# A change to a kernel

A Trainium2 kernel in raw Bass. Each change is traced through the code before it is run; then its result is given, and at the end why.

## The inputs

The reference program's inputs, by name, type and shape:

~~~text
x: float32 [4, 256, 128]
itok_B_0_15: int32 [4]
itok_B_6_14: int32 [4]
L0_cond_down_W: float32 [32, 128]
L0_cond_down_b: float32 [32]
L0_cond_up_W: float32 [128, 32]
L0_cond_up_b: float32 [128]
L0_cond_expert_W: float32 [16, 32, 32]
L0_cond_expert_b: float32 [16, 32]
L0_cond_domain_emb: float32 [16, 32]
L0_cond_ln_gamma: float32 [128]
L0_cond_ln_beta: float32 [128]
L1_cond_ln_g: float32 [128]
L1_cond_ln_b: float32 [128]
L1_cond_subj_emb: float32 [32, 64]
L1_cond_hyp_w1: float32 [64, 128]
L1_cond_hyp_b1: float32 [128]
L1_cond_hyp_w2: float32 [128, 128]
L1_cond_hyp_b2: float32 [128]
L1_cond_sty_w1: float32 [128, 64]
L1_cond_sty_b1: float32 [64]
L1_cond_sty_w2: float32 [64, 256]
L1_cond_sty_b2: float32 [256]
L1_cond_router_w: float32 [128, 8]
L1_cond_exp_w1: float32 [8, 128, 512]
L1_cond_exp_b1: float32 [8, 512]
L1_cond_exp_w2: float32 [8, 512, 128]
L1_cond_exp_b2: float32 [8, 128]
~~~

## The kernel

This version passes the check below. Parts that the changes do not touch are left out, as marked.

~~~python
from contextlib import ExitStack
import numpy as np
import concourse.bass as bass
from concourse import mybir
F32 = mybir.dt.float32
F32R = mybir.dt.float32r
BF16 = mybir.dt.bfloat16
I32 = mybir.dt.int32
ALU = mybir.AluOpType
ACT = mybir.ActivationFunctionType
AX = mybir.AxisListType.X
P = 128
B, S, D = 4, 256, 128
N = B * S
T = S // P
J = B * T
HALVES = 2
HN = N // HALVES
HB = B // HALVES
HJ = J // HALVES
A, DOMAINS = 32, 16
E, FF = 8, 512
FC = FF // P
SUBJ, SE, SH, SC = 32, 64, 128, 64
UNITS = HALVES * FC
RING = 4
LEAD = 3
PRE_ORDER = [(0, 0), (1, 0), (0, 1), (1, 1), (2, 0), (2, 1)]
WARM_LOAD, WARM_NORM = 10, (5, 6, 3, 2)
FEATURE_ROOT = 4
PRE_BLOCKS, PRE_UNITS = len(PRE_ORDER), len(PRE_ORDER) * FC
BLOCKS = PRE_ORDER + [(e, h) for e in range(3, E) for h in range(HALVES)]
N_BLOCKS, N_UNITS = len(BLOCKS), len(BLOCKS) * FC
W_RING = 6
POOL_UNITS = ()
LN_EPS, IN_EPS = 1e-5, 1e-8
C_B1, C_B2 = 0, E * UNITS
C_LNG, C_LNB, C_HB1, C_HB2, C_SB1, C_SBG, C_SBB, C_DB = range(C_B2 + E, C_B2 + E + 8)
COLS = C_DB + 1
AUG = A + 1
GROUPS = A + 2
SLOT = 64
def kind_of(q):
    if q in POOL_UNITS:
        return "pool"
    if q >= 12 and q % FC == FC - 1:
        return "mixed"
    return "psum"
def units_of(q, *kinds):
    return sum(kind_of(i) in kinds for i in range(q + 1))
class Packed:
    def __init__(self, **widths):
        self.at, self.width = {}, 0
        for name, width in widths.items():
            self.at[name] = (self.width, self.width + width)
            self.width += width
    def of(self, tile, name, rows=P):
        a, b = self.at[name]
        return tile[0:rows, a:b]
EARLY = Packed(down=A, cols=COLS, up=D, up_b=D)
STYLE = Packed(subj=SE, hyp1=SH, hyp2=SH, sty1=SC, sty2=2 * D, router=E)
class Count:
    def __init__(self):
        self.n = 0
    def add(self, k=1):
        self.n += k
        return k
def adapter_moe(nc, xT, ids, tables, early, style, ln_row, w_all, out):
    ctx = ExitStack()
    with ctx:
        def sb(name, shape, dt=F32):
            return ctx.enter_context(nc.sbuf_tensor(name, shape, dt))
        def sem(name):
            return ctx.enter_context(nc.semaphore(name))
# ... lines 75 to 131 left out
        gate_all = sb("gate_all", [P, E, N])
        w_raw = sb("w_raw", [P, E, 2 * FF])
        w_high = sb("w_high", [P, W_RING, 2 * FF], F32R)
        w_low = sb("w_low", [P, W_RING, 2 * FF], F32R)
# ... lines 136 to 142 left out
        out_sb = z
        scratch = nc.dram_tensor("gate_scratch", [E, N], F32, kind="Internal").ap()
        bank = [ctx.enter_context(nc.psum_tensor(f"bank{i}", [P, 512], F32)) for i in range(8)]
        hid_ps = bank[0:RING]
        y_ps = bank[4:6]
        misc = bank[6:8]
        sum_last = [misc[1], bank[0]]
        sum_ps = [bank[i][:, 0:T * D].rearrange("p (t d) -> p t d", d=D) for i in (0, 1, 6, 7)]
        down_ps = bank[2:4]
        up_eff_ps = bank[4][:, 0:HALVES * D]
        zT_ps = [bank[i][:, 0:S] for i in (4, 5, 6, 7)]
        se_ps, hyp1_ps, hyp2_ps, sty1_ps, gam_ps, bet_ps = (
            bank[5][0:r, c:c + B] for r, c in ((SE, 0), (SH, 8), (SH, 16), (SC, 24), (P, 32), (P, 40)))
        logit_ps = misc[0][:, S:S + J * E].rearrange("p (j e) -> p j e", e=E)
        cols = EARLY.of(early_sb, "cols")
        def col(c, rows=P):
            return cols[0:rows, c:c + 1]
        x_loaded = [sem(f"x_loaded{h}") for h in range(HALVES)]
        ids_loaded, tables_loaded, early_loaded = sem("ids_loaded"), sem("tables_loaded"), sem("early_loaded")
        style_loaded, ln0_loaded = sem("style_loaded"), sem("ln0_loaded")
        w_loaded = [sem("w0_loaded"), sem("w1_loaded"), sem("w_loaded")]
        pool_steps = sem("pool_steps")
        busy_ready = sem("busy_ready")
        ident_ready, masks_ready, ones_ready = sem("ident_ready"), sem("masks_ready"), sem("ones_ready")
        vec_steps = sem("vec_steps")
        onehots_ready = sem("onehots_ready")
        w_diag_ready, up_eff_in_psum, up_eff_ready = sem("w_diag_ready"), sem("up_eff_in_psum"), sem("up_eff_ready")
        down_in_psum, gelu_ready, sum_in_psum = sem("down_in_psum"), sem("gelu_ready"), sem("sum_in_psum")
        style_in_psum, style_ready = sem("style_in_psum"), sem("style_ready")
        gamma_beta_ready = sem("gamma_beta_ready")
        soft_in, soft_exp, soft_ln = sem("soft_in"), sem("soft_exp"), sem("soft_ln")
        centred, sum_taken = sem("centred"), sem("sum_taken")
        var_ready, std_ready = sem("var_ready"), sem("std_ready")
        z_affine, z_ready, zT_in_psum = sem("z_affine"), sem("z_ready"), sem("zT_in_psum")
        z_odd_ready = sem("z_odd_ready")
        scale_ready, affine_ready, h_ready = sem("scale_ready"), sem("affine_ready"), sem("h_ready")
        h_even_rounded, h_odd_rounded, h_odd_full = sem("h_even_rounded"), sem("h_odd_rounded"), sem("h_odd_full")
        logits_in_psum, logits_shifted, exps_ready = sem("logits_in_psum"), sem("logits_shifted"), sem("exps_ready")
        gates_ready, gates_T_in_psum, gates_T_ready = sem("gates_ready"), sem("gates_T_in_psum"), sem("gates_T_ready")
        gates_stored = sem("gates_stored")
        gate_loaded = [sem(f"gate{e}_loaded") for e in range(5)]
        w_high_ready, w_low_ready = sem("w_high_ready"), sem("w_low_ready")
        w_high_loaded = [sem(f"w_high{e}_loaded") for e in range(E)]
        hid_in_psum = sem("hid_in_psum")
        relu_steps = sem("relu_steps")
# ... lines 188 to 190 left out
        y_taken, y_added = sem("y_taken"), sem("y_added")
        y_gated_ready, first_added = sem("y_gated_ready"), sem("first_added")
        eps_ready = sem("eps_ready")
        yT_in_psum, out_ready, out_stored = sem("yT_in_psum"), sem("out_ready"), sem("out_stored")
        out_dram = out.rearrange("b (t p) d -> p (b t) d", p=P)
        block = ctx.enter_context(nc.Block())
        def quarter(q):
            return slice(q * 256, (q + 1) * 256)
        def relu_high(q):
            return relu_both(q) - (kind_of(q) == "psum")
        def relu_both(q):
            return 2 * units_of(q, "pool", "psum") + units_of(q, "mixed")
        def low_ready(q):
            if kind_of(q) == "pool":
                return low_pool, units_of(q, "pool")
            return low_vector, units_of(q, "psum", "mixed")
        def b1_col(q):
            e, h = BLOCKS[q // FC]
            return C_B1 + e * UNITS + h * FC + q % FC
        def b2_col(k):
            return col(C_B2 + BLOCKS[k][0])
        @block.sync
        def _(sp):
            sp.dma_start(ids_i[:, :], ids).then_inc(ids_loaded, 16)
            sp.dma_start(xT_sb[:, 0:HN], xT[:, 0:HN]).then_inc(x_loaded[0], 16)
            sp.dma_start(style_sb[:, :], style).then_inc(style_loaded, 16)
            sp.dma_start(ln0_sb[:, :, :], ln_row.rearrange("a b d -> a (b d)")[0, :].partition_broadcast(P)
                         ).then_inc(ln0_loaded, 16)
            for e in range(2):
                sp.dma_start(w_raw[:, e, :], w_all[:, e, :]).then_inc(w_loaded[e], 16)
            sp.wait_ge(w_high_loaded[1], 16)
            sp.dma_start(w_raw[:, 2:E, :], w_all[:, 2:E, :]).then_inc(w_loaded[2], 16)
            sp.wait_ge(gates_T_ready, 1)
            sp.dma_start(scratch.rearrange("e (j p) -> (e j) p", p=P), gates_T[:, :]).then_inc(gates_stored, 16)
            sp.wait_ge(gates_stored, 16)
            for first, end in ((3, 4), (0, 1), (1, 2), (2, 3), (4, E)):
                sp.dma_start(gate_all[:, first:end, :],
                             scratch[first:end, :].rearrange("e n -> (e n)").partition_broadcast(P)
                             ).then_inc(gate_loaded[first], 16)
            for b, samples in ((0, HB), (HB, 1), (HB + 1, 1)):
                sp.wait_ge(out_ready, b + samples)
                js = slice(b * T, (b + samples) * T)
                sp.dma_start(out_dram[:, js, :], out_sb[:, js, :]).then_inc(out_stored, 16)
            sp.wait_ge(out_stored, 16 * 3)
        @block.gpsimd
        def _(pool):
            steps = Count()
            def split_low(e, q):
                pool.wait_ge(w_loaded[min(e, 2)], 16)
                if e == 0:
                    pool.wait_ge(w_high_ready, q + 1)
                else:
                    pool.wait_ge(w_high_loaded[e], 16)
                nc.gpsimd.tensor_tensor(w_low[:, e % W_RING, quarter(q)], w_raw[:, e, quarter(q)],
                                        w_high[:, e % W_RING, quarter(q)].bitcast(F32), ALU.subtract
                                        ).then_inc(w_low_ready, 1)
            def add_block(k):
                h = BLOCKS[k][1]
                pool.wait_ge(y_taken, k + 1)
                if k - PRE_BLOCKS >= HALVES:
                    pool.wait_ge(y_added, k - PRE_BLOCKS - 1)
                nc.gpsimd.tensor_tensor(y_sum[:, h, :], y_sum[:, h, :], y_part[:, h, :], ALU.add).then_inc(y_added, 1)
            nc.gpsimd.memset(ident[:, :], 0.0).then_inc(pool_steps, steps.add())
            nc.gpsimd.iota(domain_no[:, :], pattern=[[1, DOMAINS]], base=0, channel_multiplier=0,
                           allow_small_or_imprecise_dtypes=True).then_inc(masks_ready, 1)
            pool.wait_ge(pool_steps, steps.n)
            nc.gpsimd.affine_select(out=ident[:, :], in_=ident[:, :], compare_op=ALU.not_equal, fill=1.0,
                                    base=0, pattern=[[-1, P]], channel_multiplier=1).then_inc(ident_ready, 1)
            nc.gpsimd.iota(lane[:, :], pattern=[[0, 1]], base=0, channel_multiplier=1,
# ... lines 260 to 268 left out
            nc.gpsimd.iota(rank[:, :], pattern=[[-1, E]], base=E, channel_multiplier=0,
                           allow_small_or_imprecise_dtypes=True).then_inc(masks_ready, 1)
            def split_hidden(q):
                slot = q % RING
                pool.wait_ge(relu_steps, relu_both(q))
                nc.gpsimd.tensor_tensor(hid_low[:, slot, :], hid_full[:, slot, :], hid_high[:, slot, :].bitcast(F32),
                                        ALU.subtract).then_inc(low_pool, 1)
            def gate_block(k):
                e, h = PRE_ORDER[k]
                pool.wait_ge(gate_loaded[e], 16)
                pool.wait_ge(y_taken, k + 1)
                gate = gate_all[:, e, h * HN:(h + 1) * HN]
                if e == 0:
                    nc.gpsimd.tensor_tensor(y_sum[:, h, :], y_raw[:, k, :], gate, ALU.mult).then_inc(first_added, 1)
                else:
                    pool.wait_ge(first_added, k)
                    nc.gpsimd.tensor_tensor(y_gated[:, :], y_raw[:, k, :], gate, ALU.mult).then_inc(y_gated_ready, 1)
            def add_gated(k):
                e, h = PRE_ORDER[k]
                pool.wait_ge(first_added, k)
                pool.wait_ge(y_gated_ready, sum(i > 0 for i, _ in PRE_ORDER[:k + 1]))
                nc.gpsimd.tensor_tensor(y_sum[:, h, :], y_sum[:, h, :], y_gated[:, :], ALU.add).then_inc(first_added, 1)
            def normalise(b):
                pool.wait_ge(z_affine, b + 1)
                for j in range(b * T, (b + 1) * T):
                    nc.gpsimd.tensor_scalar(z[:, j, :], x1[:, j, :], rstd[:, 1, j:j + 1], z_shift[:, j:j + 1],
                                            ALU.mult, ALU.add).then_inc(z_ready, 1)
            def load_high(e):
                if e >= W_RING:
                    pool.wait_ge(down_done, FC * (1 + max(k for k, (i, _) in enumerate(BLOCKS) if i == e - W_RING)))
                pool.dma_start(w_high[:, e % W_RING, :], w_all[:, e, :]).then_inc(w_high_loaded[e], 16)
            def split_lows(e, quarters=range(4)):
                for q in quarters:
                    split_low(e, q)
            pool.wait_ge(early_loaded, 16)
            load_high(1)
            split_lows(0)
            normalise(0)
            split_lows(1, (0, 1))
            load_high(2)
            load_high(3)
            pool.wait_ge(affine_ready, HB)
            split_lows(1, (2, 3))
            load_high(4)
            load_high(5)
            normalise(2)
            for q in POOL_UNITS:
                split_hidden(q)
            pool.wait_ge(affine_ready, B)
            split_lows(2)
            split_lows(3)
            load_high(6)
            load_high(7)
            gate_block(0)
            gate_block(1)
            add_gated(1)
            split_lows(4, (0, 1))
            gate_block(2)
            split_lows(4, (2, 3))
            gate_block(3)
            add_gated(3)
            pool.wait_ge(first_added, 4)
            add_block(6)
            split_lows(5, (0, 1))
            add_block(7)
            split_lows(5, (2, 3))
            gate_block(4)
            add_block(8)
            split_lows(6, (0, 1))
            pool.wait_ge(y_added, 3)
            add_gated(4)
            add_block(9)
            split_lows(6, (2, 3))
            gate_block(5)
            pool.wait_ge(first_added, 5)
            add_block(10)
            pool.wait_ge(y_added, 4)
            add_gated(5)
            split_lows(7)
            pool.wait_ge(first_added, 6)
            for k in range(11, N_BLOCKS - 1):
                add_block(k)
        @block.scalar
        def _(act):
            ac = nc.scalar.activation
            act.dma_start(tables_sb[:, :, :], tables).then_inc(tables_loaded, 16)
            act.dma_start(early_sb[:, :], early).then_inc(early_loaded, 16)
            act.dma_start(xT_sb[:, HN:N], xT[:, HN:N]).then_inc(x_loaded[1], 16)
            nc.scalar.preload_act_table(ACT.Gelu)
            act.wait_ge(early_loaded, 16)
            for b in range(B):
                rows = slice((b % HB) * SLOT, (b % HB) * SLOT + A)
                act.wait_ge(down_in_psum, b + 1)
                ac(hidden[rows, b // HB, :], down_ps[b // HB][rows, 0:S], ACT.Gelu,
                   bias=cols[rows, C_DB:C_DB + 1]).then_inc(gelu_ready, 1)
            nc.scalar.preload_act_table(ACT.Sqrt)
            roots = Count()
            def root(dst, src, scale, bias):
                roots.add()
                act.wait_ge(var_ready, roots.n)
                ac(dst, src, ACT.Sqrt, scale=scale, bias=bias).then_inc(std_ready, 1)
            def token_root(k, js):
                root(std[:, k, js], mv[:, k, js, 1], 1.0, eps[:, 0:1])
            def feature_root(h):
                bs = slice(h * HB, (h + 1) * HB)
                root(t_std[:, bs], t_mv[:, bs, 1], g2[:, 0:1], eps[:, 1:2])
            def tiles(b, n=1):
                return slice(b * T, (b + n) * T)
            def softplus():
                nc.scalar.preload_act_table_set("natural_log_exp_and_others")
                act.wait_ge(soft_in, 1)
                ac(soft[:, 1, :], soft[:, 0, :], ACT.Exp).then_inc(soft_exp, 1)
                act.wait_ge(soft_exp, 1)
                ac(soft[:, 2, :], soft[:, 1, :], ACT.Ln, bias=1.0).then_inc(soft_ln, 1)
                nc.scalar.preload_act_table(ACT.Sqrt)
            def round_h(h):
                b = h * HB
                act.wait_ge(scale_ready, h + 1)
                act.wait_ge(affine_ready, b + 1)
                ac(h_high[:, b, :], zT_ps[b], ACT.Identity, bias=shift_T[:, b:b + 1],
                   scale=scale_T[:, b:b + 1]).then_inc(h_even_rounded, 1)
                b += 1
                act.wait_ge(h_odd_rounded, h + 1)
                ac(h_full[:, b, :], zT_ps[b], ACT.Identity, bias=shift_T[:, b:b + 1],
                   scale=scale_T[:, b:b + 1]).then_inc(h_odd_full, 1)
            def round_first_weights():
                act.wait_ge(w_loaded[0], 16)
                for q in range(4):
                    ac(w_high[:, 0, quarter(q)], w_raw[:, 0, quarter(q)], ACT.Copy).then_inc(w_high_ready, 1)
            def relu_unit(q, between=lambda: None):
                slot = q % RING
                bias = col(b1_col(q))
                act.wait_ge(hid_in_psum, q + 1)
                if kind_of(q) == "pool":
                    ac(hid_full[:, slot, :], hid_ps[slot][:, :], ACT.Relu, bias=bias).then_inc(relu_steps, 1)
                    between()
                    ac(hid_high[:, slot, :], hid_ps[slot][:, :], ACT.Relu, bias=bias).then_inc(relu_steps, 1)
                else:
                    ac(hid_high[:, slot, :], hid_ps[slot][:, :], ACT.Relu, bias=bias).then_inc(relu_steps, 1)
                    between()
                    if kind_of(q) == "psum":
                        ac(hid_ps[slot][:, :], hid_ps[slot][:, :], ACT.Relu, bias=bias).then_inc(relu_steps, 1)
            act.wait_ge(eps_ready, 1)
            token_root(0, tiles(0, 2))
            round_first_weights()
            act.wait_ge(style_in_psum, 4)
            ac(sty1_T[:, :], sty1_ps, ACT.Relu, bias=col(C_SB1, SC)).then_inc(style_ready, 1)
            act.wait_ge(style_in_psum, 6)
            ac(gamma_raw[:, :], gam_ps, ACT.Identity, bias=col(C_SBG)).then_inc(gamma_beta_ready, 1)
            ac(beta_T[:, :], bet_ps, ACT.Identity, bias=col(C_SBB)).then_inc(gamma_beta_ready, 1)
            token_root(1, tiles(0))
            token_root(1, tiles(1))
            softplus()
            feature_root(0)
            round_h(0)
            token_root(0, tiles(2, 2))
            relu_unit(0)
            relu_unit(1, between=lambda: token_root(1, tiles(2)))
            relu_unit(2, between=lambda: token_root(1, tiles(3)))
            relu_unit(3)
            relu_unit(4)
            feature_root(1)
            relu_unit(5)
            round_h(1)
            for q in range(6, 11):
                relu_unit(q)
                if q == 8:
                    nc.scalar.preload_act_table(ACT.Exp)
            act.wait_ge(logits_shifted, 1)
            ac(gt[:, 1, :, :], gt[:, 0, :, :], ACT.Exp).then_inc(exps_ready, 1)
            for q in range(11, N_UNITS):
                relu_unit(q)
                if q == 18:
                    act.wait_ge(gates_T_in_psum, 1)
                    ac(gates_T[:, :], misc[1][0:E * J, 0:P], ACT.Copy).then_inc(gates_T_ready, 1)
        @block.tensor
        def _(pe):
            mm = nc.tensor.matmul
            def down(b):
                if b % HB == 0:
                    pe.wait_ge(x_loaded[b // HB], 16)
                row = (b % HB) * SLOT
                mm(down_ps[b // HB][row:row + A, 0:S], EARLY.of(early_sb, "down"), xT_sb[:, b * S:(b + 1) * S],
                   start=True, stop=True, tile_position=(0, row)).then_inc(down_in_psum, 1)
            def residual(b):
                for t in range(T):
                    mm(sum_ps[b][:, t, :], xT_sb[:, (b * T + t) * P:(b * T + t + 1) * P], ident[:, :],
                       start=(t == 0), stop=False, skip_group_check=True)
            def up(b):
                pe.wait_ge(gelu_ready, b + 1)
                row = (b % HB) * SLOT
                for t in range(T):
                    last = mm(sum_ps[b][:, t, :], hidden[row:row + AUG, b // HB, t * P:(t + 1) * P],
                              up_eff[row:row + AUG, b // HB, :], start=False, stop=True, skip_group_check=True)
                last.then_inc(sum_in_psum, 1)
            def transpose_z(b):
                if b % HB == HB - 1:
                    pe.wait_ge(z_odd_ready, b // HB + 1)
                else:
                    pe.wait_ge(z_ready, T * (b // HB + 1))
                for t in range(T):
                    last = nc.tensor.transpose(zT_ps[b][:, t * P:(t + 1) * P], z[:, b * T + t, :], ident[:, :])
                last.then_inc(zT_in_psum, 1)
            def router(h):
                for j in range(h * HJ, (h + 1) * HJ):
                    last = mm(logit_ps[:, j, :], h_full[:, j // T, (j % T) * P:(j % T + 1) * P],
                              STYLE.of(style_sb, "router"), start=True, stop=True, skip_group_check=True)
                last.then_inc(logits_in_psum, 1)
            def high_pair(ps, e, w, moving_high, first):
                mm(ps, w_low[:, e % W_RING, w], moving_high, start=first, stop=False)
                mm(ps, w_high[:, e % W_RING, w], moving_high, start=False, stop=False)
            def half_of(t, h):
                return t[:, h * HB:(h + 1) * HB, :].rearrange("p b s -> p (b s)")
            def first_highs(q):
                e, h = BLOCKS[q // FC]
                c = q % FC
                if c in (0, 2):
                    pe.wait_ge(w_low_ready, 4 * e + c // 2 + 1)
                high_pair(hid_ps[q % RING][:, :], e, slice(c * P, (c + 1) * P), half_of(h_high, h), True)
            def first_low(q):
                e, h = BLOCKS[q // FC]
                c = q % FC
                mm(hid_ps[q % RING][:, :], w_high[:, e % W_RING, c * P:(c + 1) * P], half_of(h_low, h),
                   start=False, stop=True).then_inc(hid_in_psum, 1)
            def first_product(q):
                first_highs(q)
                first_low(q)
            def second_product(q, between=lambda: None):
                k, c, slot = q // FC, q % FC, q % RING
                e = BLOCKS[k][0]
                if c in (0, 2):
                    pe.wait_ge(w_low_ready, 4 * e + 2 + c // 2 + 1)
                pe.wait_ge(relu_steps, relu_high(q))
                if c == 0 and k >= 2:
                    pe.wait_ge(y_taken, k - 1)
                ps, w = y_ps[k % 2][:, :], slice(FF + c * P, FF + (c + 1) * P)
                high_pair(ps, e, w, hid_high[:, slot, :], c == 0)
                between()
                pe.wait_ge(*low_ready(q))
                mm(ps, w_high[:, e % W_RING, w], hid_low[:, slot, :], start=False, stop=c == FC - 1).then_inc(down_done, 1)
            def warm(n, ps, columns=HN):
                for _ in range(n):
                    mm(ps[:, 0:columns], busy[:, :], busy[:, :].unsqueeze(1).broadcast_to([P, columns // P, P]),
                       start=True, stop=True)
# ... lines 513 to 548 left out
            sty2 = STYLE.of(style_sb, "sty2", SC)
            mm(gam_ps, sty2[:, 0:D], sty1_T[:, :], start=True, stop=True).then_inc(style_in_psum, 1)
            mm(bet_ps, sty2[:, D:2 * D], sty1_T[:, :], start=True, stop=True).then_inc(style_in_psum, 1)
            warm(WARM_NORM[0], bank[3])
            transpose_z(0)
            pe.wait_ge(soft_in, 1)
            transpose_z(1)
            warm(WARM_NORM[1], bank[3])
            pe.wait_ge(std_ready, FEATURE_ROOT)
            warm(WARM_NORM[2], bank[3], S)
            pe.wait_ge(affine_ready, HB)
            warm(WARM_NORM[3], bank[3], S)
            pe.wait_ge(h_even_rounded, 1)
            pe.wait_ge(h_odd_rounded, 1)
            for q in range(3):
                first_highs(q)
            pe.wait_ge(h_ready, 1)
            for q in range(3):
                first_low(q)
            first_product(3)
            pe.wait_ge(sum_taken, T * HB + T)
            router(0)
            second_product(0)
            first_product(4)
            second_product(1, between=lambda: transpose_z(2))
            first_product(5)
            transpose_z(3)
            second_product(2)
            for q in range(6, 8):
                first_product(q)
                second_product(q - LEAD)
            def first_highs_8():
                pe.wait_ge(h_even_rounded, HALVES)
                pe.wait_ge(h_odd_rounded, HALVES)
                first_highs(8)
            second_product(8 - LEAD, between=first_highs_8)
            pe.wait_ge(h_ready, HALVES)
            first_low(8)
            router(1)
            for q in range(9, N_UNITS):
                first_product(q)
                if q == 18:
                    pe.wait_ge(gates_ready, 1)
                    nc.tensor.transpose(misc[1][0:E * J, 0:P], gates[:, :, :].rearrange("p e j -> p (e j)"),
                                        ident[:, :]).then_inc(gates_T_in_psum, 1)
                second_product(q - LEAD)
            for q in range(N_UNITS - LEAD, N_UNITS):
                second_product(q)
            pe.wait_ge(gates_T_ready, 1)
            pe.wait_ge(y_added, N_BLOCKS - 1 - PRE_BLOCKS)
            for j in range(HJ):
                last = nc.tensor.transpose(misc[0][:, j * P:(j + 1) * P], y_sum[:, 0, j * P:(j + 1) * P], ident[:, :])
            last.then_inc(yT_in_psum, 1)
            pe.wait_ge(first_added, PRE_BLOCKS)
            for b in range(HB, B):
                for t in range(T):
                    j = (b - HB) * T + t
                    mm(sum_last[b - HB][:, t * P:(t + 1) * P], y_sum[:, 1, j * P:(j + 1) * P], ident[:, :],
                       start=(t == 0), stop=False, skip_group_check=True)
            for b in range(HB, B):
                pe.wait_ge(y_taken, N_BLOCKS - 1 + b - HB + 1)
                for t in range(T):
# ... lines 611 to 615 left out
        def _(ve):
            v = nc.vector
            steps = Count()
            def own():
                ve.wait_ge(vec_steps, steps.n)
# ... lines 621 to 628 left out
            ve.wait_ge(ids_loaded, 16)
            v.tensor_scalar(dom[:, 1:2], ids_i[:, 0:1], 0.0, float(DOMAINS - 1), ALU.max, ALU.min
                            ).then_inc(vec_steps, steps.add())
            v.tensor_scalar(dom[:, 0:1], ids_i[:, 0:1], 0.0, None, ALU.is_ge).then_inc(vec_steps, steps.add())
# ... lines 633 to 658 left out
            own()
            v.tensor_scalar(subj[:, 2, :], subj[:, 1, :], 0.0, float(SUBJ - 1), ALU.max, ALU.min
                            ).then_inc(vec_steps, steps.add())
            own()
# ... lines 663 to 669 left out
            def style_step(k):
                ve.wait_ge(style_in_psum, k + 1)
                if k == 0:
                    v.tensor_copy(se_T[:, :], se_ps).then_inc(style_ready, 1)
                elif k == 1:
                    v.tensor_scalar(hyp1_T[:, :], hyp1_ps, col(C_HB1), 0.0, ALU.add, ALU.max).then_inc(style_ready, 1)
                else:
                    v.tensor_scalar(hyp2_T[:, :], hyp2_ps, col(C_HB2), None, ALU.add).then_inc(style_ready, 1)
            def minus_abs():
                ve.wait_ge(gamma_beta_ready, 2)
                v.scalar_tensor_tensor(soft[:, 0, :], gamma_raw[:, :], -1.0, gamma_raw[:, :], ALU.mult, ALU.min
                                       ).then_inc(soft_in, 1)
            def softplus(k):
# ... lines 683 to 697 left out
            def after(stage):
                ve.wait_ge(vec_steps, mark[stage])
            def ask(key):
                asked.add()
                root_of[key] = asked.n
            def tiles(b, n=1):
                return range(b * T, (b + n) * T)
            def token_stats(k, b, src):
                for j in tiles(b):
                    v.bn_stats(stats[:, k, j, :], src(j)).then_inc(vec_steps, steps.add())
                mark["stats", k, b] = steps.n
            def token_mv(k, b, n=1):
                for i in range(n * T):
                    token_mv_step(k, b, n, i)
            def token_mv_step(k, b, n, i):
                j = b * T + i
                after(("stats", k, j // T))
                last = v.bn_aggr(mv[:, k, j, :], stats[:, k, j, :])
                if i < n * T - 1:
                    last.then_inc(vec_steps, steps.add())
                else:
                    ask(("token", k, b))
                    last.then_inc(var_ready, 1)
            def sum_stats(b):
                ve.wait_ge(sum_in_psum, b + 1)
                token_stats(0, b, lambda j: sum_ps[b][:, j % T, :])
            def sum_rstd(h):
                js = slice(h * HJ, (h + 1) * HJ)
                ve.wait_ge(std_ready, root_of["token", 0, h * HB])
                v.reciprocal(rstd[:, 0, js], std[:, 0, js]).then_inc(vec_steps, steps.add())
                mark["sum_rstd", h] = steps.n
            def centre(b):
                ve.wait_ge(var_ready, root_of["token", 0, b // HB * HB])
                for j in tiles(b):
                    v.scalar_tensor_tensor(sum_ps[b][:, j % T, :], sum_ps[b][:, j % T, :], mv[:, 0, j, 0:1],
                                           ln0_sb[:, 0, :], ALU.subtract, ALU.mult).then_inc(centred, 1)
            def adapter_out(b):
                after(("sum_rstd", b // HB))
                for j in tiles(b):
                    ve.wait_ge(centred, j + 1)
                    v.scalar_tensor_tensor(x1[:, j, :], sum_ps[b][:, j % T, :], rstd[:, 0, j:j + 1], ln0_sb[:, 1, :],
                                           ALU.mult, ALU.add).then_inc(sum_taken, 1)
            def x1_stats(b, between=None):
                ve.wait_ge(sum_taken, (b + 1) * T)
                for j in tiles(b):
                    v.bn_stats(stats[:, 1, j, :], x1[:, j, :]).then_inc(vec_steps, steps.add())
                    if between is not None and j == b * T:
                        between()
                mark["stats", 1, b] = steps.n
            def x1_rstd(b):
                js = slice(b * T, (b + 1) * T)
                ve.wait_ge(std_ready, root_of["token", 1, b])
                v.reciprocal(rstd[:, 1, js], std[:, 1, js]).then_inc(vec_steps, steps.add())
                mark["x1_rstd", b] = steps.n
            def x1_shift(b):
                js = slice(b * T, (b + 1) * T)
                after(("x1_rstd", b))
                v.scalar_tensor_tensor(z_shift[:, js], mv[:, 1, js, 0], -1.0, rstd[:, 1, js], ALU.mult, ALU.mult
                                       ).then_inc(z_affine, 1)
            def feature_stats(b):
                ve.wait_ge(zT_in_psum, b + 1)
                v.bn_stats(t_stats[:, b, :], zT_ps[b]).then_inc(vec_steps, steps.add())
                mark["f_stats", b] = steps.n
            def feature_mv(h):
                for b in range(h * HB, (h + 1) * HB):
                    after(("f_stats", b))
                    last = v.bn_aggr(t_mv[:, b, :], t_stats[:, b, :])
                    if b % HB < HB - 1:
                        last.then_inc(vec_steps, steps.add())
                last.then_inc(var_ready, 1)
                ask(("feature", h))
            def normalise(b):
                ve.wait_ge(z_affine, b + 1)
                for j in tiles(b):
                    last = v.tensor_scalar(z[:, j, :], x1[:, j, :], rstd[:, 1, j:j + 1], z_shift[:, j:j + 1],
                                           ALU.mult, ALU.add)
                    if j % T < T - 1:
                        last.then_inc(vec_steps, steps.add())
                last.then_inc(z_odd_ready, 1)
            def feature_affine(h, between=lambda k: None):
                bs = slice(h * HB, (h + 1) * HB)
                ve.wait_ge(var_ready, root_of["feature", h])
                v.tensor_scalar(t_off[:, bs], t_mv[:, bs, 0], col(C_LNG), col(C_LNB), ALU.mult, ALU.add
                                ).then_inc(vec_steps, steps.add())
                mark["f_mean", h] = steps.n
                between(0)
                after(("f_mean", h))
                v.tensor_scalar(t_off[:, bs], t_off[:, bs], -1.0, col(C_LNB), ALU.mult, ALU.add
                                ).then_inc(vec_steps, steps.add())
                mark["f_off", h] = steps.n
                between(1)
                after(("f_off", h))
                v.tensor_tensor(t_gain[:, bs], t_off[:, bs], gamma_T[:, bs], ALU.mult).then_inc(vec_steps, steps.add())
                mark["f_gain", h] = steps.n
                ve.wait_ge(std_ready, root_of["feature", h])
                v.reciprocal(t_rstd[:, bs], t_std[:, bs]).then_inc(vec_steps, steps.add())
                mark["f_rstd", h] = steps.n
                between(2)
                after(("f_gain", h))
                after(("f_rstd", h))
                v.tensor_tensor(scale_T[:, bs], gamma_g[:, bs], t_rstd[:, bs], ALU.mult).then_inc(scale_ready, 1)
                for b in range(h * HB, (h + 1) * HB):
                    v.scalar_tensor_tensor(shift_T[:, b:b + 1], t_gain[:, b:b + 1], t_rstd[:, b:b + 1],
                                           beta_T[:, b:b + 1], ALU.mult, ALU.add).then_inc(affine_ready, 1)
            def round_h(h):
                b = h * HB + 1
                ve.wait_ge(scale_ready, h + 1)
                ve.wait_ge(affine_ready, (h + 1) * HB)
                v.tensor_scalar(h_high[:, b, :], zT_ps[b], scale_T[:, b:b + 1], shift_T[:, b:b + 1], ALU.mult, ALU.add
                                ).then_inc(h_odd_rounded, 1)
            def full_h(h):
                b = h * HB
                ve.wait_ge(h_even_rounded, h + 1)
                v.tensor_scalar(h_full[:, b, :], zT_ps[b], scale_T[:, b:b + 1], shift_T[:, b:b + 1], ALU.mult, ALU.add
                                ).then_inc(vec_steps, steps.add())
                mark["h_full", h] = steps.n
            def low_h(h):
                after(("h_full", h))
                b = h * HB
                v.tensor_tensor(h_low[:, b, :], h_full[:, b, :], h_high[:, b, :].bitcast(F32), ALU.subtract
                                ).then_inc(vec_steps, steps.add())
                b += 1
                ve.wait_ge(h_odd_full, h + 1)
                ve.wait_ge(h_odd_rounded, h + 1)
                v.tensor_tensor(h_low[:, b, :], h_full[:, b, :], h_high[:, b, :].bitcast(F32), ALU.subtract
                                ).then_inc(h_ready, 1)
            def split_unit(q):
                slot, kind = q % RING, kind_of(q)
                if kind == "pool":
                    return
                low, high, ps = hid_low[:, slot, :], hid_high[:, slot, :], hid_ps[slot][:, :]
                if kind == "psum":
                    ve.wait_ge(relu_steps, relu_both(q))
                    v.tensor_tensor(low, ps, high.bitcast(F32), ALU.subtract).then_inc(low_vector, 1)
                    return
                ve.wait_ge(relu_steps, relu_high(q))
                v.tensor_scalar(ps, ps, col(b1_col(q)), 0.0, ALU.add, ALU.max).then_inc(vector_relu, 1)
                ve.wait_ge(vector_relu, units_of(q, "mixed"))
                v.tensor_tensor(low, ps, high.bitcast(F32), ALU.subtract).then_inc(low_vector, 1)
            def take_pre(k):
                ve.wait_ge(down_done, FC * (k + 1))
                v.tensor_scalar(y_raw[:, k, :], y_ps[k % 2][:, :], b2_col(k), None, ALU.add).then_inc(y_taken, 1)
            def take_block(k):
                e, h = BLOCKS[k]
                ve.wait_ge(down_done, FC * (k + 1))
                if h == 0:
                    ve.wait_ge(gate_loaded[min(e, 4)], 16)
                if k - PRE_BLOCKS >= HALVES:
                    ve.wait_ge(y_added, k - PRE_BLOCKS - 1)
                v.scalar_tensor_tensor(y_part[:, h, :], y_ps[k % 2][:, :], b2_col(k),
                                       gate_all[:, e, h * HN:(h + 1) * HN], ALU.add, ALU.mult).then_inc(y_taken, 1)
# ... lines 849 to 851 left out
            style_step(1)
            token_mv(0, 0, HB)
            style_step(2)
            ve.wait_ge(ln0_loaded, 16)
# ... lines 856 to 858 left out
            centre(1)
            x1_stats(0)
            adapter_out(1)
            token_mv(1, 0)
            x1_stats(1)
            minus_abs()
            token_mv(1, 1)
            x1_rstd(0)
            x1_shift(0)
            x1_rstd(1)
            sum_stats(2)
            x1_shift(1)
            normalise(1)
            sum_stats(3)
            softplus(0)
            feature_stats(0)
            feature_stats(1)
            softplus(1)
            feature_mv(0)
            softplus(2)
            feature_affine(0, between=lambda k: token_mv_step(0, HB, HB, k))
            token_mv_step(0, HB, HB, 3)
            round_h(0)
            full_h(0)
            low_h(0)
            sum_rstd(1)
            centre(2)
            adapter_out(2)
            x1_stats(2)
            centre(3)
            token_mv(1, 2)
            split_unit(0)
            adapter_out(3)
            x1_rstd(2)
            x1_stats(3, between=lambda: x1_shift(2))
            token_mv(1, 3)
            split_unit(1)
            x1_rstd(3)
            x1_shift(3)
            normalise(3)
            split_unit(2)
            feature_stats(2)
            feature_stats(3)
            feature_mv(1)
            split_unit(3)
            split_unit(4)
            feature_affine(1)
            round_h(1)
            full_h(1)
            low_h(1)
            for q in range(5, 8):
                split_unit(q)
            take_pre(0)
            def bc(a):
                return a.unsqueeze(2).broadcast_to([P, J, E])
            rank_b = rank[:, :].unsqueeze(1).broadcast_to([P, J, E])
            def g_shift():
                ve.wait_ge(logits_in_psum, HALVES)
                v.tensor_reduce(gs[:, 0, :], logit_ps, AX, ALU.max).then_inc(vec_steps, steps.add())
                own()
                v.tensor_tensor(gt[:, 0, :, :], logit_ps, bc(gs[:, 0, :]), ALU.subtract).then_inc(logits_shifted, 1)
            def g_first():
                ve.wait_ge(logits_shifted, 1)
                v.scalar_tensor_tensor(gt[:, 2, :, :], gt[:, 0, :, :], 0.0, rank_b, ALU.is_equal, ALU.mult
                                       ).then_inc(vec_steps, steps.add())
                own()
                v.tensor_reduce(gs[:, 1, :], gt[:, 2, :, :], AX, ALU.max).then_inc(vec_steps, steps.add())
                own()
                v.tensor_tensor(gt[:, 3, :, :], rank_b, bc(gs[:, 1, :]), ALU.is_equal).then_inc(vec_steps, steps.add())
            def g_second():
                ve.wait_ge(exps_ready, 1)
                own()
                v.scalar_tensor_tensor(gt[:, 4, :, :], gt[:, 3, :, :], -2.0, gt[:, 1, :, :], ALU.mult, ALU.add
                                       ).then_inc(vec_steps, steps.add())
                v.tensor_reduce(gs[:, 2, :], gt[:, 1, :, :], AX, ALU.max).then_inc(vec_steps, steps.add())
                own()
                v.tensor_reduce(gs[:, 3, :], gt[:, 4, :, :], AX, ALU.max).then_inc(vec_steps, steps.add())
                own()
                v.tensor_tensor(gt[:, 5, :, :], gt[:, 4, :, :], bc(gs[:, 3, :]), ALU.is_equal).then_inc(vec_steps, steps.add())
                v.tensor_tensor(gs[:, 4, :], gs[:, 2, :], gs[:, 3, :], ALU.add).then_inc(vec_steps, steps.add())
                own()
                v.tensor_tensor(gt[:, 5, :, :], gt[:, 5, :, :], rank_b, ALU.mult).then_inc(vec_steps, steps.add())
                v.reciprocal(gs[:, 4, :], gs[:, 4, :]).then_inc(vec_steps, steps.add())
                own()
                v.tensor_reduce(gs[:, 5, :], gt[:, 5, :, :], AX, ALU.max).then_inc(vec_steps, steps.add())
                v.tensor_tensor(gt[:, 6, :, :], gt[:, 1, :, :], bc(gs[:, 4, :]), ALU.mult).then_inc(vec_steps, steps.add())
                own()
                v.tensor_tensor(gt[:, 7, :, :], rank_b, bc(gs[:, 5, :]), ALU.is_equal).then_inc(vec_steps, steps.add())
            def g_gates():
                own()
                v.tensor_tensor(gt[:, 7, :, :], gt[:, 3, :, :], gt[:, 7, :, :], ALU.add).then_inc(vec_steps, steps.add())
                own()
                v.tensor_tensor(gates[:, :, :].rearrange("p e j -> p j e"), gt[:, 6, :, :], gt[:, 7, :, :], ALU.mult
                                ).then_inc(gates_ready, 1)
            g_shift()
            split_unit(8)
            g_first()
            split_unit(9)
            split_unit(10)
            split_unit(11)
            take_pre(1)
            for q in range(12, N_UNITS):
                split_unit(q)
                if q == 12:
                    g_second()
                    g_gates()
                k = q // FC - 1
                if q % FC == 2 and k < PRE_BLOCKS:
                    take_pre(k)
                elif q % FC == 2:
                    take_block(k)
            ve.wait_ge(down_done, N_UNITS)
            ve.wait_ge(y_added, N_BLOCKS - PRE_BLOCKS - 2)
            for b in range(HB, B):
                s = slice((b - HB) * S, (b - HB + 1) * S)
                v.scalar_tensor_tensor(y_part[:, 1, s], y_ps[1][:, s], b2_col(N_BLOCKS - 1),
                                       gate_all[:, E - 1, b * S:(b + 1) * S], ALU.add, ALU.mult).then_inc(y_taken, 1)
            for b, ps in enumerate((misc[0][:, 0:S], misc[0][:, S:2 * S], sum_last[0][:, 0:S], sum_last[1][:, 0:S])):
                ve.wait_ge(yT_in_psum, max(b, 1))
                v.tensor_tensor(out_sb[:, b * T:(b + 1) * T, :], ps.rearrange("p (t d) -> p t d", d=D),
                                x1[:, b * T:(b + 1) * T, :], ALU.add).then_inc(out_ready, 1)
def _padded(a):
    a = np.asarray(a)
    full = np.zeros((P,) + a.shape[1:], a.dtype)
    full[:a.shape[0]] = a
    return full
def _column(a):
    return _padded(np.reshape(a, (-1, 1)))
def _slots(a):
    full = np.zeros((HB, SLOT), np.asarray(a).dtype)
    full[:, :A] = np.asarray(a)
    return full.reshape(P, 1)
def kernel(x, itok_B_0_15, itok_B_6_14, L0_cond_down_W, L0_cond_down_b, L0_cond_up_W, L0_cond_up_b,
# ... lines 992 to 997 left out
    f = {k: np.asarray(v) for k, v in dict(
        down=L0_cond_down_W, up=L0_cond_up_W, expert=L0_cond_expert_W, b1=L1_cond_exp_b1, w1=L1_cond_exp_w1,
        w2=L1_cond_exp_w2).items()}
    b1 = np.repeat(f["b1"].reshape(E, 1, FC, P), HALVES, axis=1).reshape(E * UNITS, P).T
    cols = np.concatenate([b1, np.asarray(L1_cond_exp_b2).T, _column(L1_cond_ln_g),
                           _column(L1_cond_ln_b), _column(L1_cond_hyp_b1), _column(L1_cond_hyp_b2),
# ... lines 1004 to 1007 left out
    early = np.concatenate([f["down"].T, cols, np.tile(f["up"].T, (B, 1)), up_b], axis=1)
    tables = np.concatenate([f["expert"].transpose(1, 2, 0), np.asarray(L0_cond_expert_b).T[:, None, :],
                             np.asarray(L0_cond_domain_emb).T[:, None, :]], axis=1)
    tables = np.tile(tables, (B, 1, 1))
    ids = np.concatenate([np.repeat(np.asarray(itok_B_0_15), A).reshape(P, 1),
                          np.tile(np.asarray(itok_B_6_14), (P, 1))], axis=1)
    style = np.concatenate([_padded(L1_cond_subj_emb), _padded(L1_cond_hyp_w1), np.asarray(L1_cond_hyp_w2),
                            np.asarray(L1_cond_sty_w1), _padded(L1_cond_sty_w2), np.asarray(L1_cond_router_w)], axis=1)
    w_all = np.concatenate([f["w1"].transpose(1, 0, 2),
                            f["w2"].reshape(E, FC, P, D).transpose(2, 0, 1, 3).reshape(P, E, FF)], axis=2)
    arrays = {
        "xT": np.asarray(x).reshape(N, D).T,
        "ids": ids, "tables": tables, "early": early, "style": style,
        "ln_row": np.stack([np.asarray(L0_cond_ln_gamma), np.asarray(L0_cond_ln_beta)]).reshape(1, 2, D),
        "w_all": w_all,
    }
    arrays = {k + "_dram": np.ascontiguousarray(v) for k, v in arrays.items()}
    nc = bacc.Bacc("TRN2", target_bir_lowering=False, num_devices=1)
    args = [nc.dram_tensor(k, v.shape, mybir.dt.from_np(v.dtype), kind="ExternalInput").ap()
            for k, v in arrays.items()]
    args.append(nc.dram_tensor("out_dram", (B, S, D), F32, kind="ExternalOutput").ap())
# ... lines 1029 to 1032 left out
~~~

## The check

Each version is built for the chip and then run in the instruction-level simulator with its race detector on. The run must end, and the outputs must be finite and agree with the reference within bounds. A version can fail by a data race, a semaphore race, a deadlock, NaN or inf, wrong values, a read of memory that it has not written, or a refusal by the build. The simulator fills memory that was never written with NaN and refuses most reads of bytes that still belong to an earlier tile.

## Change 1, to the kernel above

~~~diff
--- before.py
+++ after.py
@@ -25,7 +25,8 @@
 UNITS = HALVES * FC
 RING = 4
 LEAD = 3
-PRE_ORDER = [(0, 0), (1, 0), (0, 1), (1, 1), (2, 0), (2, 1)]
+PRE_ORDER = [(0, 0), (1, 0), (2, 0), (0, 1), (1, 1), (2, 1)]
+SECOND = PRE_ORDER.index((0, 1)) * FC
 WARM_LOAD, WARM_NORM = 10, (5, 6, 3, 2)
 FEATURE_ROOT = 4
 PRE_BLOCKS, PRE_UNITS = len(PRE_ORDER), len(PRE_ORDER) * FC
@@ -160,7 +161,7 @@
         x_loaded = [sem(f"x_loaded{h}") for h in range(HALVES)]
         ids_loaded, tables_loaded, early_loaded = sem("ids_loaded"), sem("tables_loaded"), sem("early_loaded")
         style_loaded, ln0_loaded = sem("style_loaded"), sem("ln0_loaded")
-        w_loaded = [sem("w0_loaded"), sem("w1_loaded"), sem("w_loaded")]
+        w_loaded = [sem(f"w{e}_loaded") for e in range(3)] + [sem("w_loaded")]
         pool_steps = sem("pool_steps")
         busy_ready = sem("busy_ready")
         ident_ready, masks_ready, ones_ready = sem("ident_ready"), sem("masks_ready"), sem("ones_ready")
@@ -219,7 +220,8 @@
             for e in range(2):
                 sp.dma_start(w_raw[:, e, :], w_all[:, e, :]).then_inc(w_loaded[e], 16)
             sp.wait_ge(w_high_loaded[1], 16)
-            sp.dma_start(w_raw[:, 2:E, :], w_all[:, 2:E, :]).then_inc(w_loaded[2], 16)
+            sp.dma_start(w_raw[:, 2, :], w_all[:, 2, :]).then_inc(w_loaded[2], 16)
+            sp.dma_start(w_raw[:, 3:E, :], w_all[:, 3:E, :]).then_inc(w_loaded[3], 16)
             sp.wait_ge(gates_T_ready, 1)
             sp.dma_start(scratch.rearrange("e (j p) -> (e j) p", p=P), gates_T[:, :]).then_inc(gates_stored, 16)
             sp.wait_ge(gates_stored, 16)
@@ -236,7 +238,7 @@
         def _(pool):
             steps = Count()
             def split_low(e, q):
-                pool.wait_ge(w_loaded[min(e, 2)], 16)
+                pool.wait_ge(w_loaded[min(e, 3)], 16)
                 if e == 0:
                     pool.wait_ge(w_high_ready, q + 1)
                 else:
@@ -311,11 +313,10 @@
             split_lows(1, (2, 3))
             load_high(4)
             load_high(5)
+            split_lows(2, (0, 1))
             normalise(2)
-            for q in POOL_UNITS:
-                split_hidden(q)
+            split_lows(2, (2, 3))
             pool.wait_ge(affine_ready, B)
-            split_lows(2)
             split_lows(3)
             load_high(6)
             load_high(7)
@@ -324,9 +325,9 @@
             add_gated(1)
             split_lows(4, (0, 1))
             gate_block(2)
+            add_gated(2)
             split_lows(4, (2, 3))
             gate_block(3)
-            add_gated(3)
             pool.wait_ge(first_added, 4)
             add_block(6)
             split_lows(5, (0, 1))
@@ -337,10 +338,10 @@
             split_lows(6, (0, 1))
             pool.wait_ge(y_added, 3)
             add_gated(4)
+            pool.wait_ge(first_added, 5)
             add_block(9)
             split_lows(6, (2, 3))
             gate_block(5)
-            pool.wait_ge(first_added, 5)
             add_block(10)
             pool.wait_ge(y_added, 4)
             add_gated(5)
@@ -422,23 +423,23 @@
             feature_root(0)
             round_h(0)
             token_root(0, tiles(2, 2))
-            relu_unit(0)
-            relu_unit(1, between=lambda: token_root(1, tiles(2)))
-            relu_unit(2, between=lambda: token_root(1, tiles(3)))
-            relu_unit(3)
-            relu_unit(4)
-            feature_root(1)
-            relu_unit(5)
+            for q in range(10):
+                if q == 4:
+                    token_root(1, tiles(2))
+                    token_root(1, tiles(3))
+                if q == 8:
+                    feature_root(1)
+                relu_unit(q)
             round_h(1)
-            for q in range(6, 11):
+            for q in range(10, 14):
                 relu_unit(q)
-                if q == 8:
+                if q == 11:
                     nc.scalar.preload_act_table(ACT.Exp)
             act.wait_ge(logits_shifted, 1)
             ac(gt[:, 1, :, :], gt[:, 0, :, :], ACT.Exp).then_inc(exps_ready, 1)
-            for q in range(11, N_UNITS):
+            for q in range(14, N_UNITS):
                 relu_unit(q)
-                if q == 18:
+                if q == 20:
                     act.wait_ge(gates_T_in_psum, 1)
                     ac(gates_T[:, :], misc[1][0:E * J, 0:P], ACT.Copy).then_inc(gates_T_ready, 1)
         @block.tensor
@@ -566,28 +567,32 @@
             for q in range(3):
                 first_low(q)
             first_product(3)
+            second_product(0)
+            first_product(4)
+            second_product(1)
+            for q in range(5, 8):
+                first_product(q)
+                second_product(q - LEAD)
+            transpose_z(2)
+            first_product(8)
+            transpose_z(3)
+            second_product(5)
             pe.wait_ge(sum_taken, T * HB + T)
             router(0)
-            second_product(0)
-            first_product(4)
-            second_product(1, between=lambda: transpose_z(2))
-            first_product(5)
-            transpose_z(3)
-            second_product(2)
-            for q in range(6, 8):
+            for q in range(9, SECOND):
                 first_product(q)
                 second_product(q - LEAD)
-            def first_highs_8():
+            def first_of_second_half():
                 pe.wait_ge(h_even_rounded, HALVES)
                 pe.wait_ge(h_odd_rounded, HALVES)
-                first_highs(8)
-            second_product(8 - LEAD, between=first_highs_8)
+                first_highs(SECOND)
+            second_product(SECOND - LEAD, between=first_of_second_half)
             pe.wait_ge(h_ready, HALVES)
-            first_low(8)
+            first_low(SECOND)
             router(1)
-            for q in range(9, N_UNITS):
+            for q in range(SECOND + 1, N_UNITS):
                 first_product(q)
-                if q == 18:
+                if q == 20:
                     pe.wait_ge(gates_ready, 1)
                     nc.tensor.transpose(misc[1][0:E * J, 0:P], gates[:, :, :].rearrange("p e j -> p (e j)"),
                                         ident[:, :]).then_inc(gates_T_in_psum, 1)
@@ -883,32 +888,39 @@
             low_h(0)
             sum_rstd(1)
             centre(2)
+            split_unit(0)
             adapter_out(2)
             x1_stats(2)
+            split_unit(1)
+            token_mv(1, 2)
             centre(3)
-            token_mv(1, 2)
-            split_unit(0)
             adapter_out(3)
+            split_unit(2)
+            x1_stats(3)
+            token_mv(1, 3)
+            split_unit(3)
             x1_rstd(2)
-            x1_stats(3, between=lambda: x1_shift(2))
-            token_mv(1, 3)
-            split_unit(1)
+            x1_shift(2)
             x1_rstd(3)
             x1_shift(3)
             normalise(3)
-            split_unit(2)
+            split_unit(4)
+            split_unit(5)
             feature_stats(2)
             feature_stats(3)
             feature_mv(1)
-            split_unit(3)
-            split_unit(4)
+            split_unit(6)
+            split_unit(7)
             feature_affine(1)
             round_h(1)
+            split_unit(8)
+            take_pre(0)
             full_h(1)
+            split_unit(9)
             low_h(1)
-            for q in range(5, 8):
-                split_unit(q)
-            take_pre(0)
+            split_unit(10)
+            take_pre(1)
+            split_unit(11)
             def bc(a):
                 return a.unsqueeze(2).broadcast_to([P, J, E])
             rank_b = rank[:, :].unsqueeze(1).broadcast_to([P, J, E])
@@ -951,15 +963,11 @@
                 v.tensor_tensor(gates[:, :, :].rearrange("p e j -> p j e"), gt[:, 6, :, :], gt[:, 7, :, :], ALU.mult
                                 ).then_inc(gates_ready, 1)
             g_shift()
-            split_unit(8)
+            split_unit(12)
             g_first()
-            split_unit(9)
-            split_unit(10)
-            split_unit(11)
-            take_pre(1)
-            for q in range(12, N_UNITS):
+            for q in range(13, N_UNITS):
                 split_unit(q)
-                if q == 12:
+                if q == 15:
                     g_second()
                     g_gates()
                 k = q // FC - 1
~~~

### Trace

1. Hunks, in order.
 - `PRE_ORDER` is regrouped by half and `SECOND` is 12.
 - `w_loaded` becomes four semaphores; the `w_raw[:, 2:E]` load splits into expert 2 and 3..7; `split_low` uses `min(e, 3)`.
 - Pool: expert 2's splits go around `normalise(2)`; the empty `POOL_UNITS` loop goes; `add_gated(2)` replaces `add_gated(3)`; one `first_added` wait moves ahead of `add_block(9)`.
 - ACT: the relu and root interleave, and the positions of `round_h(1)`, `Exp` and the gates copy.
 - PE: `transpose_z(2)` and `(3)` (banks 6, 7), `router(0)` (bank 6), `first_highs(12)`, the gates transpose at q == 20.
 - Vector: `split_unit` and `take_pre` interleave; `g_second` at q == 15.

2. Weight loads. `w_loaded[0..2]` cover experts 0, 1, 2 and `w_loaded[3]` covers `w_raw[:, 3:E, :]`. Each semaphore has one DMA of 16, and `split_low` asks for 16 on the matching one. ACT uses only `w_loaded[0]`. The DMAs write disjoint columns of `w_raw`. Closed.

3. Ring of weights. `load_high(6)` now waits `down_done` 4·(1+3) = 16 and `load_high(7)` waits 20. Could Pool hold up what it waits for? Units 0..22 use experts 0..2 only, whose splits (`w_low_ready` up to 12) precede these loads. `take_pre` needs nothing from Pool. No cycle; slots 0 and 1 are free at 16 and 20.

4. Gated sums. `gate_block(0)` gives `first_added` 1; `gate_block(1)` and `add_gated(1)` give 2 with `y_gated_ready` 1; `gate_block(2)` and `add_gated(2)` ask `first_added` 2 and `y_gated_ready` 2, and give 3; `gate_block(3)` has e == 0, writes `y_sum[:, 1]`, and gives 4. The wait for 4 then precedes `add_block(6)` and `(7)`. `gate_block(4)` asks 4. `add_gated(4)` updates half 1 after `y_added` 3, so `add_block(7)` is done; it asks `y_gated_ready` 3 and gives 5. `pool.wait_ge(first_added, 5)` stands before `add_block(9)`, also half 1. `add_gated(5)` follows `y_added` 4 and `y_gated_ready` 4, and gives 6. The read-modify-writes of each half are ordered.

5. Roots. ACT's order is token 0 (b0-1), token 1 b0, b1, feature 0, token 0 (b2-3), token 1 b2, b3, feature 1: `var_ready` 1..8. Vector produces the same sequence: `token_mv(1, 2)` is sixth, `token_mv(1, 3)` seventh, `feature_mv(1)` eighth. ACT runs relu 0..3 before root 6; Vector runs splits 0 and 1 before `token_mv(1, 2)`, which only needs relu 0 and 1. Split 2 precedes `token_mv(1, 3)`, and relu 2 precedes root 7. No cycle.

6. Hidden slots. PE issues first 0..3, second 0, first 4, second 1, and so on up to first 8 after second 4, first 11 after second 7, second 8, then `first_highs(12)` inside second 9. Each slot's former unit has passed `low_ready` before its bank is rewritten: slot 0 for q = 12 follows second 8. The middle trip q = 13 follows second 9. The last second products are unchanged. Closed.

7. Second half start. Vector runs split 8, `take_pre(0)`, then `full_h(1)`, which waits `h_even_rounded` 2. ACT reaches `round_h(1)` after relu 9, which needs first 9. PE issues first 9 after `router(0)`, and second 8 waits `y_taken` 1, given before `full_h(1)`. Second 9 waits `h_odd_rounded` 2, from `round_h(1)` on Vector, and later `low_vector` 10 from split 9. `low_h(1)` then allows `first_low(12)`. Second 12 asks `y_taken` 2, from `take_pre(1)`. Gates: `exps_ready` follows relu 13, `g_second` follows split 15, and PE asks `gates_ready` at q = 20, when split 15 is long reachable. No deadlock.

8. Bank 6. It holds `sum_ps[2]` (columns 0..255), `zT_ps[2]` (0..255) and `logit_ps` (256..319). In the former order `router(0)` was issued before `transpose_z(2)`, so a reader released by `zT_in_psum` 3 could start only after the logits were written. Matmuls start and complete in program order, by the Trainium skill's PSUM page. The new PE order is `transpose_z(2)`, `first_product(8)`, `transpose_z(3)`, `second_product(5)`, `router(0)`.

9. Question: is Vector's read of `zT_ps[2]` in `feature_stats(2)` ordered with the four router matmuls? Its wait is `ve.wait_ge(zT_in_psum, b + 1)`, i.e. 3, raised by `transpose_z(2)`. Nothing makes it follow the router. For the other direction, the PE waits after that transpose are these.
 - `first_product(8)`: `w_low_ready` 9, from Pool, independent of `feature_stats(2)`.
 - `transpose_z(3)`: `z_odd_ready` 2, from `normalise(3)`, before splits 4 and 5.
 - `second_product(5)`: `relu_high(5)` and `low_vector` 6, from `split_unit(5)`, the instruction just ahead of `feature_stats(2)`.
 - `router(0)`: `sum_taken` 6, from `adapter_out(2)`, earlier still.
 None of them is raised by or after `feature_stats(2)`. The read and the writes are unordered in both directions.

10. Does it count when the columns differ? The Trainium skill's PSUM page says a TensorE write and a VectorE read of one bank and quadrant collide even at disjoint columns, with wrong data possible. Both accesses span all 128 partitions here. The kernel's wait `sum_taken` 6 before `router(0)` protects only this kind of sharing, since `sum_ps[2]` and `logit_ps` share no column. That wait no longer covers the bank's new reader. In time, several matmuls separate the transpose from the router, so an actual overlap needs a late Vector; a detector that goes by order need not see one.

11. Other readers of bank 6. ACT's `round_h(1)` follows relu 9, hence first 9, hence the router; `full_h(1)` follows ACT. `router(1)` follows `h_ready` 2. Bank 7's `zT_ps[3]` has no PE neighbour until the gates transpose at q = 20. Only `feature_stats(2)` is exposed.

12. Weighing. Counts, slots and progress close. The one open fault is `router(0)` writing bank 6 against `feature_stats(2)` reading it. Pages 513-548 of the listing's left-out PE lines precede this point and cannot order it. The forecast is a data race reported as a PSUM bank conflict; the remaining doubt is whether the detector judges by bank or by bytes.

Verdict before the run: it fails with a data race (chance of passing: 27 in 100).

### Result

The version failed with a data race.

~~~text
PsumBankConflict: PSUM bank conflict (core 0): PE WRITE(bank6) and the earlier DVE READ(bank6) both use PSUM bank 6, partitions 0-31, and nothing orders them: the earlier instruction is DVE instruction #115 and engine PE is only synchronized with DVE instructions through #114.
Prior Instruction I-1442 : DVE BNStats wait:S[zT_in_psum]>=3 out=[dt.float32@t_stats_set+12:[[24, 128], [1, 6]]] in=[dt.float32@bank6_set:[[512, 128], [1, 256]]]  update:S[vec_steps]++1
Current Instruction I-674 :  PE Matmult wait:S[sum_taken]>=6 out=[dt.float32@bank6_set+256:[[512, 128], [1, 8]]] in=[dt.float32@style_sb_set+640:[[648, 128], [1, 8]], dt.float32@h_full_set:[[1024, 128], [1, 128]]] start_tensor_calc=True stop_tensor_calc=True tile_size=(128, 128) tile_position=(0, 0) 
~~~

## Trying a fix

Step 9 found this fault. I-1442 is `feature_stats(2)` reading bank 6 after `zT_in_psum` 3; I-674 is a matmul of `router(0)`. PE is synchronized only through DVE #114, not #115. The repair must restore order: `router(0)` before `transpose_z(2)` puts both bank writes ahead of the read.

~~~diff
--- before.py
+++ after.py
@@ -574,10 +574,10 @@
                 first_product(q)
                 second_product(q - LEAD)
+            pe.wait_ge(sum_taken, T * HB + T)
+            router(0)
             transpose_z(2)
             first_product(8)
             transpose_z(3)
             second_product(5)
-            pe.wait_ge(sum_taken, T * HB + T)
-            router(0)
             for q in range(9, SECOND):
                 first_product(q)
~~~

The router now completes before the transpose that raises `zT_in_psum` 3, so the Vector read follows both writes. The moved `sum_taken` 6 wait cannot stall: `second_product(4)` already waits for `split_unit(4)`, which follows `adapter_out(2)`. No count changes, and `router(1)` still waits for `h_ready` 2, after all readers of `zT_ps[2]`. A later fault hidden by this one is the remaining risk, and it looks small. Chance of passing: 88 in 100.

The patched version passed the check.

The pass confirms that the new order satisfies the detector and that the moved wait does not stall; the patched version was not run on a chip. The patch cures the fault: it adds no wait, and the program's order really changes. It gives up only the router's place behind `second_product(5)`, and the rest of change 1 stays. No run tested the other hunks alone.

## Why change 1 failed

The deciding rule is that disjoint columns of one bank and quadrant still conflict: the message and the Trainium skill's PSUM page agree.

Before the change, PE program order protected these lines: `router(0)` stood ahead of `transpose_z(2)`, and matmuls complete in program order, so the count that releases `feature_stats(2)` implied finished logits.

On a chip (not run) an overlap raises PSUM_COLLISION and can corrupt the statistics, by that page. Overlap is plausible: `split_unit(5)` releases the read and the one matmul left before the router.

The trace in hindsight. The forecast was right, and by the real cause. Step 9 decided it, by comparing the pair with every PE wait between.

One side remark is false: step 10's "an actual overlap needs a late Vector". `feature_stats(2)` follows `split_unit(5)` on Vector, and that split's `low_vector` 6 also releases PE, with one 512-column matmul before `router(0)`. A Vector on time therefore reads close to the router's writes.

The counts recheck: `zT_in_psum` 3, `sum_taken` 6, `w_low_ready` 9, `load_high` waits 16 and 20. The result settles step 12's doubt: the detector judges by bank and partitions, not bytes. No second fault showed, and the pass of the patched version supports the closed checks.

To carry over. When PE instructions are reordered in a kernel whose PSUM tensors share a bank, recheck each PE write against other engines' reads and writes of any column of that bank in the same 32-partition quadrants, and find the wait, alone or together with PE program order, that separates them.
